# A change to a kernel

A Trainium2 kernel in raw Bass. Each change is traced through the code before it is run; then its result is given, and at the end why.

## The inputs

From the reference program:

~~~python
kernel_name = 'mk_macaron_d2_jaxref_r8_de8af8'
~~~

The reference program's inputs, by name, type and shape:

~~~text
L0_attn_xq: float32 [8, 512, 128]
L0_attn_time_mix_k: float32 [1, 1, 128]
L0_attn_time_mix_v: float32 [1, 1, 128]
L0_attn_time_mix_r: float32 [1, 1, 128]
L0_attn_time_mix_g: float32 [1, 1, 128]
L0_attn_time_decay: float32 [16]
L0_attn_time_faaaa: float32 [16]
L0_attn_W_r: float32 [128, 128]
L0_attn_W_k: float32 [128, 128]
L0_attn_W_v: float32 [128, 128]
L0_attn_W_g: float32 [128, 128]
L0_attn_W_o: float32 [128, 128]
L0_attn_ln_w: float32 [128]
L0_attn_ln_b: float32 [128]
L0_ffn_w_router: float32 [128, 8]
L0_ffn_w_gating: float32 [128, 8]
L0_ffn_w_gate: float32 [8, 128, 512]
L0_ffn_w_up: float32 [8, 128, 512]
L0_ffn_w_down: float32 [8, 512, 128]
L1_attn_w_qkv: float32 [3, 16, 8, 128]
L1_attn_w_o: float32 [128, 128]
L1_ffn_router_w: float32 [8, 128]
L1_ffn_router_b: float32 [8]
L1_ffn_expert_w: float32 [8, 128, 128]
L1_ffn_expert_b: float32 [8, 128]
~~~

## The kernel

This version passes the check below. Parts that the changes do not touch are left out, as marked.

~~~python
from contextlib import ExitStack
import concourse.bass as bass
import numpy as np
from concourse import mybir
F32 = mybir.dt.float32
F16 = mybir.dt.float16
BF16 = mybir.dt.bfloat16
ALU = mybir.AluOpType
ACT = mybir.ActivationFunctionType
AX_X = mybir.AxisListType.X
ds = bass.ds
P = 128
BANK = 512
LN_EPS = 1e-5
GN_EPS = 1e-5
HEAD_DIV = 8.0
# ... lines 17 to 23 stand in the diff
EXP_CAP = 1e30
NB, S, C = 8, 512, 128
SUB = S // P
NS = NB * SUB
E, F = 8, 512
H, K = 16, 8
NG, HG = 4, 4
GC = HG * K
HR = P // HG
# ... lines 33 to 44 left out
    at, out = 0, {}
# ... lines 46 to 49 left out
LIN, LIN_N = columns([("mixed", 4 * C), ("wo_r", C), ("experts", E * C), ("router", E), ("q", C), ("k", C), ("v", C), ("wo_m", C)])
# ... lines 51 to 58 left out
def build(nc, x, ffn_router, ffn_w, lin, col, bias, con, half, big, out):
    with ExitStack() as ctx:
        def sb(name, cols, dt=F32):
            return ctx.enter_context(nc.sbuf_tensor(name, [P, cols], dt))
        def sem(name):
            return ctx.enter_context(nc.semaphore(name))
        psum = ctx.enter_context(nc.psum_tensor("psum", [P, 8 * BANK], F32))
        def bank(i, a=0, b=BANK):
            return psum[:, i * BANK + a:i * BANK + b]
# ... lines 68 to 76 left out
        raw = sb("raw", LIN_N + E * C + E)
# ... lines 78 to 94 left out
        def carve(cols, dt=F32):
            n = cols if dt == F32 else (cols + 1) // 2
            t = scratch[:, place[0]:place[0] + n]
            place[0] += n
            assert place[0] <= limit[0], (place[0], limit[0])
            return t if dt == F32 else t.bitcast(dt)
# ... lines 101 to 148 left out
        y_parts = [carve(S, F16) for _ in range(2)]
        carve_from(ffn_end)
        e_w = [carve(E * C + E, F16) for _ in range(2)]
        bias_w = carve(E * C + E, F16)
        m_w = [carve(4 * C, F16) for _ in range(2)]
        set_end = place[0]
        e_max = carve(SUB)
        e_shift = carve(SUB * E)
        e_exp = carve(SUB * E)
        e_sum = carve(SUB)
# ... lines 159 to 165 stand in the diff
        e_z = [carve(S) for _ in range(2)]
        e_rows = e_z[0].bitcast(F16)
        q_parts = carve(4 * S, F16)
        k_parts = carve(4 * S, F16)
        q_stack = [[t[:, g * S:(g + 1) * S] for g in range(NG)] for t in (carve(NG * S, F16), ffn_u[0][:, 0:NG * S])]
        k_stack = [[t[:, g * S:(g + 1) * S] for g in range(NG)] for t in (carve(NG * S, F16), ffn_u[0][:, NG * S:2 * NG * S])]
        neg_max = [carve(HG * SUB) for _ in range(2)]
        neg_below = carve(HG * SUB)
        max_row = carve(P, F16)
# ... lines 175 to 207 left out
        def stack_tile(t, odd, g, rows=slice(0, P), a=0, n=S):
# ... lines 209 to 211 left out
        ident16 = half_("ident")
# ... lines 213 to 223 left out
        def xseq(t, b, before=0):
# ... lines 225 to 227 left out
        def by(t, n):
            return t.rearrange("p (n c) -> p n c", n=n)
        def over(t, n, c):
            return t.rearrange("p (n o) -> p n o", o=1).to_broadcast([P, n, c])
# ... lines 232 to 248 left out
            "h_lo_ready_by_pool", "h_slot_free")]
        s_acc = sem("expert_added")
        s_ewhi, s_ewlo, s_bhi, s_blo = [sem(n) for n in ("e_w_hi", "e_w_lo", "bias_hi", "bias_lo")]
# ... lines 252 to 260 stand in the diff
        plan, seen = [], dict(F=0, E=0, R=0, M=0)
        for i, kind in enumerate(PHASES):
            plan.append(dict(i=i, kind=kind, n0=i * NS, use=seen[kind], next=PHASES[i + 1:i + 2]))
            seen[kind] += 1
        def splits(f, b):
            return f == 0 and isinstance(b, int) and b == 0
        def next_weights(ph, b):
            return bool(ph["next"]) and isinstance(b, int) and b == NB - 2
        VECTOR_LOWS = 6
        MORE_LOWS = sum(k % 4 != 2 for k in range(VECTOR_LOWS))
        def opens_late(f, b):
            return f == 1 and isinstance(b, int) and b == 0
# ... lines 273 to 282 left out
        def begin(eng, i):
# ... lines 284 to 286 left out
            if before["kind"] == "F":
                eng.wait_ge(s_acc, (before["use"] + 1) * NB * E)
            if before["kind"] == "E":
                eng.wait_ge(s_eadd, (before["use"] + 1) * NS + LEAD)
            if before["kind"] == "R":
                eng.wait_ge(s_rout, NB + 1)
            if before["kind"] == "M":
                eng.wait_ge(s_mout, NB)
# ... lines 295 to 311 left out
        s_yTp, s_yohi, s_yolo, s_mop, s_mout = [sem(n) for n in (
# ... lines 313 to 336 left out
        def _(sp):
# ... lines 338 to 345 left out
            for e in range(E):
# ... lines 347 to 349 left out
                sp.dma_start(raw[:, 3 * F * q:3 * F * (q + 1)], ffn_w[e]).then_inc(s_wraw[q], 16)
# ... lines 351 to 359 left out
            sp.dma_start(raw[:, 0:LIN_N], lin).then_inc(s_lin, 16)
# ... lines 361 to 364 left out
            def x_high(n, b):
                sp.wait_ge(s_xhi, n + SUB)
                sp.dma_start(by(xseq(x_hi, b), SUB), x_halves[:, 0:S], transpose=True).then_inc(s_xturn, 16)
            def x_low(n, b):
                sp.wait_ge(s_xlo, n + SUB)
                sp.dma_start(by(xseq(x_lo, b), SUB), x_halves[:, S:2 * S], transpose=True).then_inc(s_xturn, 16)
            def turn_x(i, b):
                n = plan[i]["n0"] + SUB * b
                x_high(n, b)
                x_low(n, b)
# ... lines 375 to 377 left out
            def rwkv():
                n0 = plan[1]["n0"]
                sp.wait_ge(s_rzero, SUB + 3)
                def load(b, ready, parts, stack, done):
# ... lines 382 to 384 left out
                    for g in range(NG):
                        sp.dma_start(stack_tile(stack, b % 2, g), stack_rows(parts, g)).then_inc(done[g], 16)
# ... lines 387 to 390 left out
                turn_x(1, 2)
# ... lines 392 to 398 left out
                        x_low(n0 + SUB * (b + 3), (b + 3) % NB)
            rwkv()
            begin(sp, 2)
# ... lines 402 to 410 stand in the diff
                sp.wait_ge(s_mset, 2)
                def q_load(b, g):
                    sp.wait_ge(s_mqlo, b + 1)
# ... lines 414 to 449 left out
            for b in range(NB - 1):
                if b + 3 < NB:
                    turn_x(5, b + 3)
                sp.wait_ge(s_eadd, plan[-1]["use"] * NS + SUB * (b + 1) + LEAD)
# ... lines 454 to 459 left out
        def _(pool):
# ... lines 461 to 468 left out
            pool.memset(by(x_hi[:], NB)[:, :, 0:XPAD], 0.0).then_inc(s_pool_const, 1)
            pool.memset(by(x_lo[:], NB)[:, :, 0:XPAD], 0.0).then_inc(s_pool_const, 1)
# ... lines 471 to 474 left out
            def ffn(ph, start, rest):
# ... lines 476 to 495 left out
                def body(b, last):
                    c = c0 + b * CHUNKS
                    for k in range(CHUNKS):
                        if not (last and k + 2 >= CHUNKS):
                            h_low(c + k + 2, (k + 2) % CHUNKS, opens_late(f, b) and k + 2 < CHUNKS)
                        if opens_late(f, b):
                            rwkv(plan[ph["i"] - 1], k)
                        if not f and next_weights(ph, b) and k % 4 == 0 and 0 < k <= 4 * SUB:
                            pool.memset(v_by_head[k // 4 - 1], 0.0).then_inc(s_rzero, 1)
                        if not f and next_weights(ph, b) and k == 20:
                            for t in (r_parts, kr_parts):
                                pool.memset(t[:, (PARTS - 1) * S:PARTS * S], 0.0).then_inc(s_rzero, 1)
                            pool.tensor_scalar(minus, ident16, -W_UP, None, ALU.mult).then_inc(s_rzero, 1)
                        if k == 9 and (not isinstance(b, int) or b < NB - 2 or ph["next"]):
                            prep_rstd(n0 + SUB * b + LEAD)
                        if k == 16 and last:
                            prep_rstd(n0 + SUB * b + LEAD + SUB)
                        if k in (7, 11, 15, 19) and not last:
                            exps(r0 + b + 1, k // 4 - 1)
# ... lines 515 to 522 stand in the diff
                body(NB - 2, False)
                body(NB - 1, True)
            def moe(ph):
                n0, use = ph["n0"], ph["use"]
                t0 = use * NS
# ... lines 528 to 535 left out
                def add(b):
                    pool.wait_ge(s_ez, t0 + SUB * (b + 1) + SUB)
                    pool.tensor_tensor(seq(x_tok, b), seq(x_tok, b), e_z[b % 2], ALU.add).then_inc(s_eadd, SUB)
                if use == 0:
# ... lines 540 to 545 left out
                    for v in v_aug:
                        pool.memset(by(v, SUB * H)[:, :, K:2 * K], 1.0).then_inc(s_mset, 1)
# ... lines 548 to 643 left out
        def _(act):
            def prep_xT(n, b, at=6):
                act.wait_ge(s_xT, n + SUB)
                act.activation(xseq(x_hi, b), prep_psum(at), ACT.Copy).then_inc(s_xhi, SUB)
            def x_upper(n):
# ... lines 649 to 651 left out
                act.activation(x_halves[:, 0:S], x_norm[:], ACT.Copy).then_inc(s_xhi, SUB)
            def ffn(ph, start, rest):
                f, n0 = ph["use"], ph["n0"]
                r0, c0 = f * NB, f * NB * CHUNKS
                def split_weight(e, t):
# ... lines 657 to 659 left out
                    act.activation((ffn_g, ffn_u, ffn_d)[t][0][:, e * F:(e + 1) * F], raw[:, a:a + F], ACT.Copy, scale=W_UP).then_inc(s_whi, 1)
                def silu(c, k):
# ... lines 662 to 664 left out
                    act.activation(gate_act[k % 2], bank(k % 2), ACT.Silu, scale=W_DOWN).then_inc(s_s, 1)
                def h_high(c, k):
                    act.wait_ge(s_h, c + 1)
                    act.wait_ge(s_hfree, c + 1)
                    act.activation(h_hi[k % HSLOTS], h32[k % HSLOTS], ACT.Copy).then_inc(s_hhi, 1)
# ... lines 670 to 677 left out
                def rwkv_positions():
                    act.activation(w_key, decay_neg, ACT.Exp, scale=con_("to_end"))
                    act.activation(w_chunk, decay_row, ACT.Exp, scale=float(P))
                    act.activation(w_query, con_("position"), ACT.Exp, scale=decay_row).then_inc(s_rexp, 1)
                def rwkv_weights(j, k):
                    if k == 7 and j < 2:
                        act.wait_ge(s_rset, 5 + j)
                        act.activation(mix_w[j][0], mixed[j], ACT.Copy).then_inc(s_rwhi, 1)
                    if k == 0 and j == 2:
                        act.activation(r_wo[0], raw_("wo_r"), ACT.Copy, scale=W_UP).then_inc(s_rwhi, 1)
                def late_weights(j, k):
                    n = (E * C + E) // 2
                    c = slice(j % 2 * n, j % 2 * n + n)
                    if k == 0 and j < 2:
                        a = LIN["experts"][0] + c.start
                        act.activation(e_w[0][:, c], raw[:, a:a + n], ACT.Copy, scale=W_UP).then_inc(s_ewhi, 1)
                    if k == 0 and j >= 2:
                        act.activation(bias_w[:, c], bias_raw[:, c], ACT.Copy, scale=W_UP).then_inc(s_bhi, 1)
# ... lines 696 to 702 stand in the diff
                if 1 in start:
                    if f == 0:
                        act.wait_ge(s_fr, 16)
                        act.activation(fr_w[0][:], fr_raw[:], ACT.Copy, scale=W_UP).then_inc(s_frhi, 1)
# ... lines 707 to 732 left out
                def body(b, last):
                    c = c0 + b * CHUNKS
                    for k in range(CHUNKS):
                        if not (last and k + 3 >= CHUNKS):
                            silu(c + k + 3, k + 3)
                        if not (last and k + 2 >= CHUNKS):
                            h_high(c + k + 2, k + 2)
                        if k == 13:
                            x_upper(n0 + SUB * b + LEAD)
                        if k == 21 and last:
                            x_upper(n0 + SUB * b + LEAD + SUB)
                        if splits(f, b) and k == 0:
                            split_weight(2, 0)
                            split_weight(2, 1)
                        if splits(f, b) and k % FC == 1 and k < FC * (E - 2):
                            split_weight(2 + k // FC, 2)
                        if splits(f, b) and k % FC == 3 and k < FC * (E - 3):
                            split_weight(3 + k // FC, 0)
                            split_weight(3 + k // FC, 1)
                        if next_weights(ph, b):
                            if k == 0:
                                act.wait_ge(s_lin, 48)
                                act.wait_ge(s_con, 48)
                            (late_weights if f else rwkv_weights)(k // 8, k % 8)
                        if last and ph["next"] == ("R",):
                            rwkv(plan[ph["i"] + 1], early=k)
                        if opens_late(f, b):
                            rwkv(plan[ph["i"] - 1], late=k)
# ... lines 761 to 767 left out
            def moe(ph, start, rest):
                n0, use = ph["n0"], ph["use"]
                t0, b0 = use * NS, use * NB
                def exps(b):
                    act.wait_ge(s_esh, b + 1)
                    act.activation(e_exp, e_shift, ACT.Exp, scale=W_DOWN).then_inc(s_eexp, 1)
# ... lines 774 to 784 stand in the diff
                    act.wait_ge(s_eadd, SUB * b + SUB)
                    c = slice(k * P, (k + 1) * P)
                    act.activation(e_z[odd][:, c], e_pick[:, c], ACT.Copy, scale=e_prob[odd][:, k:k + 1]).then_inc(s_ez, 1)
                if use == 0 and start:
                    act.wait_ge(s_erows, 3)
                    exps(b0)
                    weights(b0, 0)
                if use and start:
                    b, what = start
                    if what == "exps":
                        exps(b0 + b)
                    if what == "weights":
                        weights(b0 + b, b % 2)
                    if what == "others":
                        others(b0 + b, b % 2, 4 if b else 5)
                    if what == "x high":
                        x_upper(n0 + SUB * b)
                    if what in range(SUB):
                        weigh(t0 + SUB * b + what, b0 + b, what, b % 2)
                if not rest:
# ... lines 805 to 811 stand in the diff
                            attention(plan[ph["i"] - 1], 3, False)
                            weights(b0 + 1, 1)
                        if k == 1 and prep and not (isinstance(b, int) and b == 0):
                            x_upper(n0 + SUB * b + LEAD)
                        if k == 3 and more:
                            others(b0 + b + 1, 1 - odd)
                        if k == 0 and not more and ph["next"] == ("M",):
                            attention(plan[ph["i"] + 1], 1, False)
                        if more or use == 0:
                            weigh(t0 + SUB * b + k, b0 + b, k, odd)
                        if k == 0 and more:
                            exps(b0 + b + 1)
                    if more:
                        weights(b0 + b + 1, 1 - odd)
# ... lines 826 to 833 left out
            def rwkv(ph, early=None, late=None):
# ... lines 835 to 837 left out
                def high(b, at, ready, loaded, parts, done):
# ... lines 839 to 844 left out
                    act.activation(parts, twice(at), ACT.Copy, scale=W_DOWN).then_inc(done, 1)
# ... lines 846 to 849 left out
                def r_low(b, at=PROJ):
                    act.wait_ge(s_rrest, b + 1)
                    act.activation(r_parts[:, 2 * S:3 * S], bank(at), ACT.Copy, scale=W_DOWN).then_inc(s_rlo, 1)
                def k_low(b, at=PROJ):
                    act.wait_ge(s_krest, b + 1)
                    act.activation(kr_parts[:, S:2 * S], bank(at), ACT.Copy, scale=W_DOWN).then_inc(s_klo, 1)
                def values(u, n, at=KV):
                    act.wait_ge(s_kv, u + 1)
                    act.wait_ge(s_av, u + 1)
                    act.activation(own_columns(n), bank(at, C, 2 * C).rearrange("p (g r c) -> p r g c", g=NG, r=HG), ACT.Copy,
                                   scale=W_DOWN).then_inc(s_vbyh, 1)
                def y_copy(b):
# ... lines 862 to 864 left out
                    act.activation(gn_set(b)[1], bank(Y), ACT.Copy, scale=1.0 / HEAD_DIV).then_inc(s_y8, 1)
                def squares(b):
                    if 0 < b < NB - 1:
                        act.wait_ge(s_grb, b)
                    act.activation(gn_set(b)[2], bank(Y), ACT.Square, scale=1.0 / HEAD_DIV).then_inc(s_ysq, 1)
                def gate_silu(b):
                    act.wait_ge(s_gp, b + 1)
                    act.activation(gn_set(b)[3], bank(gn_set(b)[6]), ACT.Silu, scale=W_DOWN).then_inc(s_sg, 1)
                def widen_rstd(b):
                    act.wait_ge(s_grstd, b + 1)
                    g_wide, g_rstd = gn_set(b)[2], gn_set(b)[5]
                    act.activation(by(g_wide, SUB * H), over(g_rstd, SUB * H, K), ACT.Copy).then_inc(s_gwide, 1)
                def y_high(b):
                    act.wait_ge(s_yg, b + 1)
                    act.activation(y_parts[0], gn_set(b)[1], ACT.Copy).then_inc(s_yghi, 1)
# ... lines 880 to 904 left out
                def body(b, before, more):
                    u = SUB * b
                    values(u + 2, 2)
                    if more:
                        r_high(b + 1)
                    if more:
                        r_low(b + 1)
                    values(u + 3, 3)
                    if more:
                        values(u + 4, 0)
                    if before:
                        gate_silu(b - 1)
                        widen_rstd(b - 1)
                    if b + 2 < NB:
                        k_high(b + 2)
                    y_copy(b)
                    if more:
                        values(u + 5, 1)
                    if b + 2 < NB:
                        k_low(b + 2)
                    squares(b)
                    if before:
                        y_high(b - 1)
                    if b + 3 < NB + 2:
                        x_upper(n0 + SUB * (b + 3))
# ... lines 930 to 1086 left out
        def _(dve):
# ... lines 1088 to 1117 left out
            def ffn(ph, start, rest):
# ... lines 1119 to 1272 left out
                def body(b, last):
                    c, q = c0 + b * CHUNKS, q0 + b * E
                    static = isinstance(b, int)
                    first = static and b == 0
# ... lines 1277 to 1345 left out
            def moe(ph, start, rest):
                n0, use = ph["n0"], ph["use"]
                t0, b0 = use * NS, use * NB
                def step(b, k):
                    dve.wait_ge(s_estep, b * E_STEPS + k)
                def route(b):
                    dve.wait_ge(s_elg, b + 1)
                    dve.tensor_reduce(e_max, by(bank(7, 0, SUB * E), SUB), AX_X, ALU.max).then_inc(s_estep, 1)
                    step(b, 1)
                    dve.tensor_tensor(by(e_shift, SUB), by(bank(7, 0, SUB * E), SUB), over(e_max, SUB, E), ALU.subtract).then_inc(s_esh, 1)
                def select(b):
                    dve.wait_ge(s_esh, b + 1)
                    dve.scalar_tensor_tensor(e_rank, e_shift, 0.0, con_("rev_index"), ALU.is_ge, ALU.mult).then_inc(s_estep, 1)
                    step(b, 2)
# ... lines 1360 to 1366 stand in the diff
                    step(b, 4)
                    dve.wait_ge(s_eprob, b)
                    dve.reciprocal(e_rec, e_sum).then_inc(s_erec, 1)
# ... lines 1370 to 1376 stand in the diff
                    dve.wait_ge(s_eprob, b0 + b + 1)
                    x_sub = sub(x_tok, SUB * b + k)
                    dve.scalar_tensor_tensor(x_sub, e_pick[:, k * P:(k + 1) * P], e_prob[b % 2][:, k:k + 1], x_sub, ALU.mult, ALU.add).then_inc(s_elast, 1)
                def statistics(bx):
# ... lines 1381 to 1386 stand in the diff
                if use and start:
                    b, what = start
                    if what == "route":
                        route(b0 + b)
                    if what == "select":
                        select(b0 + b)
                    if what == "invert":
                        invert_sum(b0 + b)
                    if what == "spread":
                        prep_bn(n0 + SUB * b, SUB * b)
                    if what == "statistics":
# ... lines 1398 to 1405 left out
                for b in range(use, NB):
                    more = b < NB - 1
                    for k in range(SUB):
# ... lines 1409 to 1414 left out
                        if k == 0 and b + 3 < last:
                            if b + 3 >= NB:
                                dve.wait_ge(s_eadd, t0 + SUB * (b + 4 - NB) + LEAD)
                            if use:
                                dve.wait_ge(s_mout, b + 4)
# ... lines 1420 to 1428 left out
            def rwkv(ph, early=None, late=None):
                n0 = ph["n0"]
                def r_weighed(b, at=PROJ):
                    dve.wait_ge(s_rhi, b + 1)
                    dve.wait_ge(s_av, SUB * b)
                    dve.tensor_tensor(by(seq(r_decay, b % 2), SUB), by(bank(at), SUB),
                                      w_query.rearrange("p (o i) -> p o i", o=1).to_broadcast([P, SUB, P]), ALU.mult).then_inc(s_rdec, 1)
                def weigh_keys(u, n, at=KV):
# ... lines 1437 to 1440 left out
                    dve.tensor_tensor(by(k_w[n], H), by(bank(at, 0, C), H), over(w_key, H, K), ALU.mult).then_inc(s_kw, 1)
# ... lines 1442 to 1451 left out
                def weigh(u, n):
                    dve.wait_ge(s_attp, u + 1)
                    dve.wait_ge(s_av, u + 3)
                    dve.tensor_tensor(att[n % 2], psum[:, ATT * BANK:(ATT + HG) * BANK], w_intra, ALU.mult).then_inc(s_attw, 1)
# ... lines 1456 to 1493 left out
                def body(b, before, more):
                    static = isinstance(b, int)
                    stats = not static or b + 3 < (NB + 2 if ph["next"] else NB)
                    bx = (b + 3) % NB if static else b + 3
                    u = SUB * b
                    new_state(b, 1)
                    weigh(u + 1, 1)
                    weigh_keys(u + 2, 2)
                    if before:
                        variance(b - 1)
                    if more:
                        r_weighed(b + 1)
                    new_state(b, 2)
                    if before == 2:
                        add(b - 2)
                    weigh(u + 2, 2)
                    if stats:
                        if static and b + 3 >= NB:
                            dve.wait_ge(s_rout, b + 5 - NB)
                        prep_bn(n0 + SUB * b + SUB * 3, SUB * bx)
                    if more:
                        weigh_keys(u + 4, 0)
                    if stats:
                        dve.wait_ge(s_xn, n0 + SUB * b + SUB * 3)
                    weigh(u + 3, 3)
                    if stats:
                        prep_aggr(n0 + SUB * b + SUB * 3, True)
                    if more:
                        new_state(b + 1, 0)
                        weigh(u + 4, 0)
                    if before:
                        normed(b - 1)
                    if more:
                        weigh_keys(u + 5, 1)
                    if before:
                        gated(b - 1)
# ... lines 1530 to 1541 left out
            def attention(ph, start, rest):
# ... lines 1543 to 1549 left out
                def maxima(u, g, n):
# ... lines 1551 to 1556 left out
                    pair = psum[:, 2 * (n % 2) * BANK:2 * (n % 2 + 1) * BANK]
# ... lines 1558 to 1675 left out
        def _(pe):
# ... lines 1677 to 1685 left out
            def three(dst, lhs, rhs, first=True, last=True):
                pe.matmul(dst, lhs[0], rhs[0], start=first, stop=False)
                pe.matmul(dst, lhs[0], rhs[1], start=False, stop=False)
                return pe.matmul(dst, lhs[1], rhs[0], start=False, stop=last)
            def ffn(ph, start, rest):
# ... lines 1691 to 1704 left out
                def gate(c, k, b, first):
                    if not first:
                        pe.wait_ge(s_s, c - 1)
                    three(bank(k % 2), part(ffn_g, k), [xseq(t, b) for t in (x_hi, x_lo)]).then_inc(s_g, 1)
                def up(c, k, b, first):
                    if not first:
                        pe.wait_ge(s_h, c - 1)
                    three(bank(5 + k % 2), part(ffn_u, k), [xseq(t, b) for t in (x_hi, x_lo)]).then_inc(s_u, 1)
# ... lines 1713 to 1757 left out
                def body(b, last):
                    c, q = c0 + b * CHUNKS, q0 + b * E
                    static = isinstance(b, int)
                    for k in range(CHUNKS):
                        kk = k + AHEAD
                        bk = b + kk // CHUNKS
                        if splits(f, b) and kk < CHUNKS and kk % FC == 0:
                            pe.wait_ge(s_wlo, 3 * (kk // FC) + 2)
                        if kk == CHUNKS and not last:
                            x_ready(b + 1)
                        if kk < CHUNKS or not last:
                            gate(c + kk, kk % CHUNKS, bk, False)
                            up(c + kk, kk % CHUNKS, bk, False)
                        if k == 1 and not last:
                            logits(r0 + b + 1, b + 1)
                        if splits(f, b) and k % FC == 0:
                            pe.wait_ge(s_wlo, 3 * (k // FC) + 3)
                        if k % FC == 0 and not (static and b == 0 and f == 0 and k < 2 * FC):
                            pe.wait_ge(s_acc, q + k // FC - 1)
                        if last and k == CHUNKS - 1 and ph["next"] == ("E",):
                            pe.wait_ge(s_s, c + CHUNKS)
                            moe(plan[ph["i"] + 1], True, False)
                        down(c + k, q, k, opens_late(f, b))
                        if last and ph["next"] == ("R",):
                            rwkv(plan[ph["i"] + 1], early=k)
                        if opens_late(f, b):
                            rwkv(plan[ph["i"] - 1], late=k)
# ... lines 1785 to 1789 left out
            def moe(ph, start, rest):
                n0, use = ph["n0"], ph["use"]
                t0, b0 = use * NS, use * NB
                ones = half_("ones")
                def parts(s):
                    return [xsub(t, s) for t in (x_hi, x_lo)]
                def ecols(a, b):
                    return [w[:, a:b] for w in e_w]
                def logits(b, s, n):
                    pe.wait_ge(s_xturn, turned(n))
                    pe.wait_ge(s_esh, b)
                    for q in range(SUB):
                        dst = bank(7, q * E, (q + 1) * E)
# ... lines 1803 to 1831 stand in the diff
                        logits(b0 + b, SUB * b, n0 + SUB * (b + 1))
                    if what == "others":
                        others(b0 + b, 4 if b else 5)
                    if what in range(2 * SUB):
# ... lines 1836 to 1864 stand in the diff
                            attention(plan[ph["i"] + 1], 1, False)
                        if k == 3 and more:
# ... lines 1867 to 1877 stand in the diff
            pe.sem_inc(s_ez, SUB)
            pe.sem_inc(s_eadd, LEAD)
            for s in (s_rout, s_mop):
                pe.sem_inc(s, 1)
            def rwkv(ph, early=None, late=None):
                n0 = ph["n0"]
                def project(dst, j, rhs):
                    w = [[t[:, j * C:(j + 1) * C] for t in mix_w[m]] for m in range(2)]
                    three(dst, w[0], rhs[0], True, False)
                    return three(dst, w[1], rhs[1], False, True)
# ... lines 1888 to 1894 left out
                def r_rest(b, at=PROJ):
                    pe.wait_ge(s_rhi, b + 1)
                    pe.wait_ge(s_rdec, b + 1)
                    pe.matmul(bank(at), minus, r_parts[:, 0:S], start=False, stop=True, skip_group_check=True).then_inc(s_rrest, 1)
# ... lines 1899 to 1901 left out
                def k_rest(b, at=PROJ):
                    pe.wait_ge(s_khi, b + 1)
                    pe.matmul(bank(at), minus, kr_parts[:, 0:S], start=False, stop=True, skip_group_check=True).then_inc(s_krest, 1)
                def weighed_keys(b, n):
                    return (SUB - 1) * b + min(n, SUB - 1)
                def keys_values(u, b, n, at=KV):
# ... lines 1908 to 1911 left out
                    first = C if n == SUB - 1 else 0
# ... lines 1913 to 1915 left out
                    three(bank(at, first, 2 * C), chunk[1], w[1], False, True).then_inc(s_kv, 1)
                def state_product(u, b, n, at=KV):
                    pe.wait_ge(s_vbyh, u + 1)
                    pe.wait_ge(s_kw, weighed_keys(b, n) + 1)
                    for g in range(NG):
                        rows = slice(g * GC, (g + 1) * GC)
                        ins = pe.matmul(bank(at, 2 * C, 3 * C)[rows], k_w[n][:, rows], own_columns(n).rearrange("p r g c -> p g r c"), start=True, stop=True)
                    ins.then_inc(s_stp, 1)
                def scores(u, b, n, odd):
# ... lines 1925 to 1929 left out
                    for g in range(NG):
                        for r in range(HG):
                            rows = slice(r * HR, (r + 1) * HR)
# ... lines 1933 to 1935 left out
                def outputs(u, b, n):
# ... lines 1937 to 1939 left out
                    else:
                        pe.wait_ge(s_state, (SUB - 1) * b + n)
                        pe.wait_ge(s_rdec, b + 1)
                        for g in range(NG):
                            rows = slice(g * GC, (g + 1) * GC)
# ... lines 1945 to 2016 left out
                def body(b, odd, before, prep, more):
                    keys = not isinstance(b, int) or b + 2 < NB
                    u = SUB * b
                    scores(u + 1, b, 1, odd)
                    state_product(u + 1, b, 1)
                    if isinstance(b, int) and b == 0:
                        begin(pe, ph["i"])
                    if more:
                        r_proj(b + 1)
                    keys_values(u + 2, b, 2)
                    if before:
                        gn_var(b - 1)
                    if before == 2:
                        out_proj(b - 2)
                    state_product(u + 2, b, 2)
                    outputs(u, b, 0)
                    scores(u + 2, b, 2, odd)
                    if more:
                        r_rest(b + 1)
                    keys_values(u + 3, b, 3)
                    if before:
                        g_proj(b - 1)
                    if prep:
                        pe.wait_ge(s_rlo, b + (2 if more else 1))
                    if more:
                        keys_values(u + 4, b + 1, 0)
                    scores(u + 3, b, 3, odd)
                    outputs(u + 1, b, 1)
                    outputs(u + 2, b, 2)
                    if more:
                        state_product(u + 4, b + 1, 0)
                    if keys:
                        k_proj(b + 2)
                    if more:
                        scores(u + 4, b + 1, 0, 1 - odd)
                    outputs(u + 3, b, 3)
                    if before:
                        gn_rstd(b - 1)
                    if more:
                        keys_values(u + 5, b + 1, 1)
                    if keys:
                        k_rest(b + 2)
# ... lines 2059 to 2070 left out
            def attention(ph, start, rest):
# ... lines 2072 to 2074 left out
                def parts(b):
                    return [xseq(t, b) for t in (x_hi, x_lo)]
                def q_proj(b, at=7):
                    pe.wait_ge(s_xturn, turned(n0 + SUB * b + SUB))
                    three(bank(at), wq, parts(b)).then_inc(s_mqp, 1)
                def k_proj(b, at=7):
                    three(bank(at), wk, parts(b)).then_inc(s_mkp, 1)
# ... lines 2082 to 2100 left out
                def by_query(u, g, n, odd):
                    first, pieces = query_tile(n)
# ... lines 2103 to 2106 left out
                    for m, (i, k, w, at) in enumerate(pieces):
                        for x in range(2):
                            rows = head(first + x)
                            ins = pe.matmul(bank(2 * (n % 2) + x, at, at + w * P), q_stack[odd][g][rows, i * P:(i + 1) * P],
                                            k_stack[odd][g][rows, k * P:(k + w) * P], start=m == 0, stop=n > 1 and m == len(pieces) - 1,
                                            skip_group_check=True)
# ... lines 2113 to 2140 left out
                def out_proj(b, at=7):
                    pe.wait_ge(s_yolo, b + 1)
                    for n in range(SUB):
                        ins = three(bank(at, n * P, (n + 1) * P), [t[:, n * P:(n + 1) * P] for t in yo], wo)
                    ins.then_inc(s_mop, 1)
                if start == 1:
# ... lines 2147 to 2152 stand in the diff
                    transpose_out(NB - 1, 1, 6)
                if start == 4:
                    out_proj(NB - 1, 6)
                if not rest:
                    return
                nxt = plan[ph["i"] + 1]
                for n in range(2):
                    pe.wait_ge(s_epick, NS + 1 + n)
# ... lines 2161 to 2434 left out
    for name, parts in (("k_hi", (0, 2)), ("k_lo", (1,)), ("q_hi", (0, 1)), ("q_lo", (2,))):
# ... lines 2436 to 2438 left out
    after = np.where(c[None, :] > c[:, None], NEG_BIG, 0.0)
    big = np.concatenate([np.eye(P), after, after.T], axis=1)
    return (np.concatenate([con[n] for n in CON], axis=1), np.concatenate([half[n] for n in HALF], axis=1), big.astype(mybir.dt.np(BF16)))
def lay_out(v):
    def rows(a):
# ... lines 2444 to 2448 left out
    lin = dict(mixed=np.concatenate([v["L0_attn_W_" + n].T for n in "rkvg"], axis=1), wo_r=v["L0_attn_W_o"].T,
               experts=v["L1_ffn_expert_w"].transpose(2, 0, 1).reshape(C, E * C), router=v["L1_ffn_router_w"].T,
# ... lines 2451 to 2471 left out
~~~

## The check

Each version is built for the chip and then run in the instruction-level simulator with its race detector on. The run must end, and the outputs must be finite and agree with the reference within bounds. A version can fail by a data race, a semaphore race, a deadlock, NaN or inf, wrong values, a read of memory that it has not written, or a refusal by the build. The simulator fills memory that was never written with NaN and refuses most reads of bytes that still belong to an earlier tile.

## Change 1, to the kernel above

~~~diff
--- before.py
+++ after.py
@@ -17,7 +17,9 @@
 GATE_TEMP = 0.1
 W_UP = 2.0 ** 6
 W_DOWN = 1.0 / W_UP
-E_OUT = 2.0 ** 15
+E_OUT = 2.0 ** 14
+E_PUSH = 2.0 ** 16 - 2.0 ** 12
+E_GROUP = 32
 M_UP = 2.0 ** 12
 M_DOWN = 1.0 / M_UP
 NEG_BIG = -1e30
@@ -159,7 +161,8 @@
         e_rec = carve(SUB)
         e_rank = carve(SUB * E)
         e_first = carve(SUB)
-        e_not = carve(SUB * E, F16)
+        e_not = raw[:, 0:S // 2].bitcast(F16)
+        e_bias = raw[:, S // 2:S // 2 + BANK // 2].bitcast(F16)
         e_prob = [carve(SUB) for _ in range(2)]
         e_out = [carve(S, F16) for _ in range(2)]
         e_pick = carve(S)
@@ -252,9 +255,19 @@
         s_elg, s_esh, s_eexp, s_erec, s_eprob, s_enot, s_eoutp, s_eout = [sem(n) for n in (
             "e_logits_in_psum", "e_logits_shifted", "e_exp", "e_sum_inverse", "e_prob_ready", "e_not_chosen",
             "e_not_chosen_transposed", "e_not_chosen_rows")]
-        s_erows_in, s_erows = sem("e_rows_loaded"), sem("e_rows_set")
+        s_erows_in, s_erows, s_ebias = sem("e_rows_loaded"), sem("e_rows_set"), sem("e_bias_rows_placed")
         s_estep = sem("e_routing_step")
         E_STEPS = 4
+        def expert_banks(t):
+            if t < 2:
+                return t
+            if t < NS - 3:
+                return (2, 1, 0)[(t - 2) % 3]
+            if t < NS + SUB:
+                return t % 2
+            return (2, 0, 1)[(t - NS - SUB) % 3]
+        def picked_before(t):
+            return 3 + max([s for s in range(t) if expert_banks(s) == expert_banks(t)], default=-1)
         s_ey, s_epick, s_ez, s_eadd = [sem(n) for n in ("e_experts_in_psum", "e_expert_picked", "e_weighted", "e_added")]
         s_elast = sem("last_batch_added")
         s_st = sem("stored")
@@ -402,9 +415,16 @@
             sp.dma_start(e_rows[0:E, :], half[0:E, EXPERT_ROWS:HALF_N]).then_inc(s_erows_in, 16)
             for b in range(2, NB):
                 turn_x(2, b)
-            for b in range(3):
-                turn_x(3, b)
-            for b in range(3, NB):
+            turn_x(3, 0)
+            sp.wait_ge(s_erows, 3)
+            sp.wait_ge(s_blo, 2)
+            for i in range(4):
+                c = slice(i % 2 * BANK, (i % 2 + 1) * BANK)
+                row = i * E_GROUP
+                sp.dma_start(e_bias[row:row + E, :], bias_w[0:E, c]).then_inc(s_ebias, 16)
+                sp.dma_start(e_bias[row + E:row + E + 1, :], bias_w[32:33, c]).then_inc(s_ebias, 16)
+                sp.dma_start(e_bias[row + E + 1:row + E + 2, :], bias_w[64:65, c]).then_inc(s_ebias, 16)
+            for b in range(1, NB):
                 turn_x(3, b)
             turn_x(4, 0)
             def attention():
@@ -515,8 +535,8 @@
                         if k == 24 and splits(f, b):
                             clear_bias()
                         if k == 16 and f and next_weights(ph, b):
-                            for t in e_out:
-                                pool.memset(t, 1.0).then_inc(s_erows, 1)
+                            pool.memset(e_not, 1.0 / E_OUT).then_inc(s_erows, 1)
+                            pool.memset(e_bias, 0.0).then_inc(s_erows, 1)
                 body(0, False)
                 with pool.Fori(1, NB - 2) as b:
                     body(b, False)
@@ -696,7 +716,7 @@
                     if k == 4 and j == 3:
                         act.wait_ge(s_erows_in, 16)
                         act.wait_ge(s_bhi, 2)
-                        act.activation(bias_w[0:E, 0:E * C], e_rows[0:E], ACT.Copy, scale=-E_OUT).then_inc(s_erows, 1)
+                        act.activation(bias_w[0:E, 0:E * C], e_rows[0:E], ACT.Copy, scale=-E_PUSH).then_inc(s_erows, 1)
                     if k == 5 and j == 0:
                         a = LIN["q"][0]
                         act.activation(m_w[0], raw[:, a:a + 4 * C], ACT.Copy, scale=W_UP).then_inc(s_mwhi, 1)
@@ -774,11 +794,11 @@
                 def weights(b, odd):
                     act.wait_ge(s_erec, b + 1)
                     act.activation(e_prob[odd], e_rec, ACT.Copy, scale=0.5 * W_DOWN).then_inc(s_eprob, 1)
-                def others(b, odd, at=4):
+                def others(b, odd, at=6):
                     act.wait_ge(s_eoutp, b + 1)
                     if not isinstance(b, int) or b > 1:
                         act.wait_ge(s_ey, SUB * b - SUB)
-                    act.activation(e_out[odd][0:E, :], bank(at)[0:E], ACT.Copy, scale=E_OUT).then_inc(s_eout, 1)
+                    act.activation(e_out[odd], bank(at), ACT.Copy, scale=E_OUT).then_inc(s_eout, 1)
                 def weigh(t, b, k, odd):
                     act.wait_ge(s_epick, t + 3)
                     act.wait_ge(s_eprob, b + 1)
@@ -805,7 +825,7 @@
                     return
                 if use == 0:
                     begin(act, ph["i"])
-                    others(b0, 0)
+                    others(b0, 0, 4)
                 def body(b, odd, prep, more):
                     for k in range(SUB):
                         if use and isinstance(b, int) and b == 1 and k == 0:
@@ -1360,7 +1380,9 @@
                     dve.tensor_reduce(e_first, by(e_rank, SUB), AX_X, ALU.max).then_inc(s_estep, 1)
                     step(b, 3)
                     dve.wait_ge(s_eoutp, b)
-                    dve.tensor_tensor(by(e_not, SUB), by(e_rank, SUB), over(e_first, SUB, E), ALU.not_equal).then_inc(s_enot, 1)
+                    rank = e_rank.rearrange("p (q o e) -> p q o e", q=SUB, o=1).to_broadcast([P, SUB, P // E_GROUP, E])
+                    first = e_first.rearrange("p (q o c) -> p q o c", q=SUB, o=1).to_broadcast([P, SUB, P // E_GROUP, E])
+                    dve.tensor_tensor(e_not.rearrange("p (q o c) -> p q o c", q=SUB, c=E_GROUP)[:, :, :, 0:E], rank, first, ALU.not_equal).then_inc(s_enot, 1)
                 def invert_sum(b):
                     dve.wait_ge(s_eexp, b + 1)
                     dve.tensor_reduce(e_sum, by(e_exp, SUB), AX_X, ALU.add).then_inc(s_estep, 1)
@@ -1370,7 +1392,8 @@
                 def pick_expert(t, k):
                     dve.wait_ge(s_ey, t + 1)
                     dve.wait_ge(s_ez, t + 1)
-                    experts = psum[:, 2 * (k % 2) * BANK:2 * (k % 2 + 1) * BANK]
+                    at = 2 * expert_banks(t)
+                    experts = psum[:, at * BANK:(at + 2) * BANK]
                     dve.tensor_reduce(e_pick[:, k * P:(k + 1) * P], experts.rearrange("p (e c) -> p c e", e=E), AX_X, ALU.max).then_inc(s_epick, 1)
                 def add_picked(b, k):
                     dve.wait_ge(s_epick, t0 + SUB * b + k + 3)
@@ -1381,6 +1404,7 @@
                     dve.wait_ge(s_xn, n0 + SUB * bx)
                     prep_aggr(n0 + SUB * bx, True)
                 if use == 0 and start:
+                    dve.wait_ge(s_erows, 3)
                     route(b0)
                     select(b0)
                     invert_sum(b0)
@@ -1803,29 +1827,35 @@
                         pe.matmul(dst, ones, bias_w[:, E * C:E * C + E], start=True, stop=False)
                         ins = three(dst, parts(s + q), ecols(E * C, E * C + E), False)
                     ins.then_inc(s_elg, 1)
-                def products(t, s, k, halves=range(2)):
-                    pe.wait_ge(s_epick, t + 1)
+                def products(t, s, halves=range(2)):
+                    pe.wait_ge(s_epick, picked_before(t))
                     for half_of in halves:
                         a = half_of * BANK
-                        three(bank(2 * (k % 2) + half_of), parts(s), ecols(a, a + BANK), True, False)
-                def bias_and_others(b, k, odd):
-                    if k == 0:
+                        three(bank(2 * expert_banks(t) + half_of), parts(s), ecols(a, a + BANK))
+                def bias_and_others(b, tiles, odd):
+                    if 0 in tiles:
                         pe.wait_ge(s_eout, b + 1)
-                    for half_of in range(2):
-                        a = half_of * BANK
-                        ins = pe.matmul(bank(2 * (k % 2) + half_of), e_out[odd][:, k * P:(k + 1) * P], bias_w[:, a:a + BANK], start=False, stop=True)
-                    ins.then_inc(s_ey, 1)
-                def others(b, at=4):
+                        if b == 0:
+                            pe.wait_ge(s_ebias, 12 * 16)
+                    for i, k in enumerate(tiles):
+                        for half_of in range(2):
+                            rows = slice((2 * i + half_of) * E_GROUP, (2 * i + half_of + 1) * E_GROUP)
+                            ins = pe.matmul(bank(2 * expert_banks(b * SUB + k) + half_of), e_out[odd][rows, k * P:(k + 1) * P], e_bias[rows, :],
+                                            start=False, stop=True, skip_group_check=True)
+                        ins.then_inc(s_ey, 1)
+                def others(b, at=6):
                     pe.wait_ge(s_enot, b + 1)
                     pe.wait_ge(s_eout, b)
+                    if b == NB + 2:
+                        pe.wait_ge(s_mout, NB)
                     for k in range(SUB):
-                        ins = pe.matmul(bank(at, k * P, (k + 1) * P)[0:E], e_not[:, k * E:(k + 1) * E], ident16, start=True, stop=True)
+                        ins = pe.matmul(bank(at, k * P, (k + 1) * P), e_not[:, k * P:(k + 1) * P], ident16, start=True, stop=True)
                     ins.then_inc(s_eoutp, 1)
                 if use == 0 and start:
                     pe.wait_ge(s_ewlo, 2)
                     pe.wait_ge(s_blo, 2)
                     logits(b0, 0, n0 + LEAD)
-                    products(t0, 0, 0)
+                    products(t0, 0)
                 if use and start:
                     b, what = start
                     if what == "logits":
@@ -1836,29 +1866,32 @@
                         k = what // 2
                         if k < 2:
                             pe.wait_ge(s_p1used, QT * UNITS + 1 + k)
-                        products(t0 + SUB * b + k, SUB * b + k, k, (what % 2,))
+                        products(t0 + SUB * b + k, SUB * b + k, (what % 2,))
                     if what in ("bias 0", "bias 1", "bias 2", "bias 3"):
-                        bias_and_others(b0 + b, int(what[-1]), b % 2)
+                        bias_and_others(b0 + b, (int(what[-1]),), b % 2)
                 if not rest:
                     return
                 if use == 0:
-                    others(b0)
+                    others(b0, 4)
                     pe.wait_ge(s_acc, 2 * NB * E - 1)
-                    products(t0 + 1, 1, 1, (0,))
-                    bias_and_others(b0, 0, 0)
+                    products(t0 + 1, 1, (0,))
+                    bias_and_others(b0, (0,), 0)
                     begin(pe, ph["i"])
-                    products(t0 + 1, 1, 1, (1,))
-                    bias_and_others(b0, 1, 0)
+                    products(t0 + 1, 1, (1,))
+                    bias_and_others(b0, (1,), 0)
                 def body(b, odd, first, more):
                     nx, sx = n0 + SUB * b + LEAD, SUB * b + LEAD
                     for k in range(SUB):
                         if not (first and k < 2):
-                            products(t0 + b * SUB + k, b * SUB + k, k)
-                            if use and isinstance(b, int) and b == 1 and k == 0:
+                            products(t0 + b * SUB + k, b * SUB + k)
+                            if use and b == 1 and k == 0:
                                 attention(plan[ph["i"] - 1], 3, False)
-                            if use and isinstance(b, int) and b == 1 and k == 1:
+                            if use and b == 1 and k == 1:
                                 attention(plan[ph["i"] - 1], 4, False)
-                            bias_and_others(b0 + b, k, odd)
+                            if not more:
+                                bias_and_others(b0 + b, (k,), odd)
+                            elif k % 2:
+                                bias_and_others(b0 + b, (k - 1, k), odd)
                         if k == (1 if first else 0) and more:
                             logits(b0 + b + 1, sx - SUB, nx)
                         if k == 0 and not more and ph["next"] == ("M",):
@@ -1867,11 +1900,8 @@
                             others(b0 + b + 1)
                 if use == 0:
                     body(0, 0, True, True)
-                body(1, 1, False, True)
-                with pe.Fori(1, NB // 2 - 1) as pair:
-                    for odd in range(2):
-                        body(2 * pair + odd, odd, False, True)
-                body(NB - 2, 0, False, True)
+                for b in range(1, NB - 1):
+                    body(b, b % 2, False, True)
                 body(NB - 1, 1, False, False)
             pe.sem_inc(s_hfree, HSLOTS)
             pe.sem_inc(s_epick, 2)
@@ -2147,6 +2177,7 @@
                     for c, n in ((s_p1used, 2), (s_p2exp, 2), (s_p2, SCORED), (s_pvq, USED)):
                         pe.sem_inc(c, n)
                     pe.wait_ge(s_mwlo, 1)
+                    pe.wait_ge(s_epick, NS - 3)
                     q_proj(0, 5)
                     k_proj(0, 4)
                 if start == 3:
~~~

### Trace

1. Hunks in order.
- Constants: `E_OUT` halves, `E_PUSH` and `E_GROUP` are new.
- `e_not` and the new `e_bias` are laid over `raw[:, 0:512]`.
- `s_ebias`, `expert_banks` and `picked_before` are new; expert tiles now rotate over three bank pairs (0-1, 2-3, 4-5).
- SP copies bias rows to `e_bias` with 12 DMAs between `turn_x(3, 0)` and `turn_x(3, 1)`.
- Pool sets `e_not` and `e_bias` in place of `e_out`.
- ACT scales rows by `-E_PUSH`; `others` reads all of bank 6 and writes all of `e_out`.
- DVE writes `e_not` through a four-group broadcast, and picks from the rotated pair.
- PE: `products` closes its group, `bias_and_others` uses 32-row operands and pairs two tiles, `others` moves to bank 6, and the loop is unrolled.
- Attention `start == 1` gains a wait on `s_epick`.

2. Does the arithmetic stay in range? `e_not` holds 1, 0 or 2^-14, the smallest normal fp16. The transpose times 2^14 gives 16384, 0 or 1. `E_PUSH` is 65536 - 4096 = 61440, below 65504. The product is about -1.007e9 against -1.074e9 before: an unchosen expert still loses the max, and the chosen one gets 0. The range is sound.

3. Is the layout consistent? `e_not[:, k*128:(k+1)*128]` has groups of 32, eight choices followed by 24 constants. After transposition, rows 0-7 of each group hold choices and rows 8-31 hold 1. `e_bias` group i takes half i % 2: push rows at 0-7, `bias_w` row 32 at row 8, row 64 at row 9, and memset zeros at 10-31. `bias_and_others` uses group 2i + half_of, so its half agrees. The loads of rows 32 and 64 of `bias_raw`, from which ACT writes those rows of `bias_w`, are left out, so their content is not decided by the printed lines.

4. Are the DVE operands legal? The views are [P, 4, 4, 8]: three free dimensions besides the partition, the 3-D pattern form. Rank steps are 8, 0, 1; output steps are 128, 32, 1. Shapes match.

5. Who owns `raw[:, 0:512]`? `mixed` is 4 * 128 = 512 columns. `mixed` is consumed for RWKV during f = 0, while the late weights read `experts` and `q`, beyond column 512. The memsets come at f = 1, b = 6, k = 16. Overlap closed.

6. Is `e_bias` ordered? SP waits `s_erows` 3, which counts two memsets and the ACT row write; ACT waited `s_bhi` 2 before it. SP also waits `s_blo` 2. PE waits 12 * 16 = 192, the full total, before batch 0. DVE waits `s_erows` 3 before `select`. Does SP block others? `turn_x(3, 0)` precedes the wait; the row writes occur at b = 6, k = 16 and 28, and need no later phase-3 turn. No cycle appears there.

7. Pair rotation in the first MoE: tiles 0, 1 use pairs 0, 1; tile 2 pair 2; 3 pair 1; 4 pair 0; 5 pair 2. PE adds 2 to `s_epick`, so tile s picked means 3 + s, exactly `picked_before`. Tile 5 waits 5, tile 2 picked. Its bias was issued with (2, 3) at k = 3. Tile 7 waits 7, tile 4 picked, whose bias went out with (4, 5). Tile 27 uses pair 1, 28 pair 0, 29 pair 1: wait 30, tile 27 picked, bias issued at batch 6's k = 3. Tiles 28-31 get biases singly. No circular wait.

8. Second MoE: 32-35 use pairs 0, 1, 0, 1; 36 pair 2, 37 pair 0 (prior 34), 38 pair 1 (prior 35), 39 pair 2 (prior 36). The bias pair (36, 37) precedes product 39. Tiles 60-63 are single. Closed on picks.

9. Do the row groups collide in PSUM? The Trainium skill's PSUM page forbids different row tiles writing one bank together. In a pair, groups 0-3 target four different banks, and the preceding products use all 128 rows. Start False adds because the products set the bits in all columns; the skill says matmuls complete in program order.

10. Bank 4 at the first MoE: `others(b0, 4)` is read by ACT, and `bias_and_others(b0, (0,), 0)` waits `s_eout` 1 before product 2 writes banks 4 and 5. `begin(pe, ...)` also waits for all FFN adds. Closed.

11. Bank 6: `others(b)` waits `s_eout` b, so the earlier ACT copy is complete. At batch 10, the new `s_mout` wait of NB guards `out_proj(NB - 1, 6)`. Attention's `q_proj(0, 5)` and `k_proj(0, 4)` wait `s_epick` 29, tile 26 picked, the last user of pair 2. Closed.

12. Does product 36 overwrite bank 4 while ACT reads it? The start pieces place `others` for batch 9 in bank 4. Product 36 waits only `picked_before(36)` = 3 + 26 = 29, met long before. Its `s_eout` wait of 10 comes later, in the paired bias. An earlier PE wait on a later ACT result would order them; the attention schedule is left out. The same holds for attention's last use of bank 5.

13. Does the delayed bias of tile 36 stall DVE? Old order: product 36, attention 3, bias 36, product 37, attention 4. Now bias 36 follows attention 4, whose `out_proj` waits `s_yolo` 8. If the low half of y is made behind `pick_expert(36)` on DVE, a cycle forms. ACT runs attention 3 before `weigh(36)`, so its part is free; the DVE lines there are left out. `logits` of batch 2 also moved before bias 36, yet its x turn comes from `turn_x(5, 2)`, before SP's loop starting at `turn_x(5, 3)`.

14. Remaining: ACT overwrites `e_out[odd]` after `s_ey` 4b - 4, covering batch b - 2's last tile, and constants in rows 8-31 are rewritten each time by the full copy. DVE rewrites `e_not` only after `s_eoutp` b. Both close.

15. No printed line establishes a failure. The riskiest new access is product 36 in banks 4-5 straight after the attention phase, with the delayed bias 36 next; their closing lines are not printed. The pick waits, the 192-count wait and the `s_mout` wait close the visible hazards. The forecast is a pass, with a PSUM race and then a deadlock as the leading alternatives.

Verdict before the run: it passes the check (chance of passing: 66 in 100).

### Result

The version failed with a data race.

~~~text
PsumBankConflict: PSUM bank conflict (core 0): Activation READ(psum) and the earlier PE WRITE(psum) both use PSUM bank 4, partitions 0-31, and nothing orders them: the earlier instruction is PE instruction #14203 and engine Activation is only synchronized with PE instructions through #14200.
Prior Instruction I-23164 :  PE Matmult out=[dt.float32@psum_set+2048:[[4096, 128], [1, 512]]] in=[dt.float16@scratch_set+10880:[[52880, 128], [1, 512]], dt.float16@x_lo_set+544:[[4224, 128], [1, 128]]] start_tensor_calc=False stop_tensor_calc=True tile_size=(128, 128) tile_position=(0, 0) 
Current Instruction I-5846 : ACT Activation wait:S[e_experts_in_psum]>=32 out=[dt.float16@scratch_set+15752:[[52880, 128], [1, 512]]] in=[dt.float32@psum_set+2048:[[4096, 128], [1, 512]], 0, 16384, 0] func=ActivationFunctionType.Copy  update:S[e_not_chosen_rows]++1
~~~

## Trying a fix

Step 12 found it. Activation `I-5846`, with wait 32 and scale 16384, is `others(9, 1, 4)`; PE #14203 is product 36's third matmul in bank 4, and Activation is synchronized only through #14200. Product 36 must wait `s_eout` 10 itself, which also covers bank 5.

~~~diff
--- before.py
+++ after.py
@@ -1830,4 +1830,6 @@
                 def products(t, s, halves=range(2)):
                     pe.wait_ge(s_epick, picked_before(t))
+                    if t == NS + SUB:
+                        pe.wait_ge(s_eout, NB + 2)
                     for half_of in halves:
                         a = half_of * BANK
~~~

The tenth `s_eout` increment comes from the reading copy itself, so product 36 follows it. Activation's knowledge of PE stops at #14200, ahead of product 36, so the copy needs nothing behind the new wait and no cycle should arise from it. The main remaining risk is hidden: bias 36 now follows attention 4, and if DVE makes the low half of y behind its pick of tile 36, a deadlock would show next. Chance of passing: 73 in 100.

The patched version passed the check.

The run confirms that ordering product 36 behind the tenth `s_eout` removes the race and brings no deadlock; the patched version was not run on a chip. It cures the fault. PE gives up starting product 36, and attention part 3 behind it, during ACT's copy. ACT's copy of `others(8)` out of bank 5 was already ordered, because `others(9)` on PE waits `s_eout` 9. Attention's own last use of bank 5 is in left-out lines.

## Why change 1 failed

The rule is that two engines' accesses to the same quadrant of a PSUM bank must be ordered, so a TensorE write that reuses the bank must come after the other engine's last read there. Product 36's wait on the pick of tile 26 does not do that. Before the change `bank(2 * (k % 2) + half_of)` kept products in banks 0 to 3. A chip could be harmed too (not run): the Trainium skill's PSUM page says an overlap in one bank and quadrant raises a collision with mostly wrong reads, and an earlier product would replace the choices.

The trace in hindsight. Step 12 asked the right question and had the right numbers. It then relied on a supposed wait: "An earlier PE wait on a later ACT result would order them". No printed wait supported it: the `s_eout` wait in `others` on PE is `pe.wait_ge(s_eout, b)`, which is 9, and attention parts 3 and 4 come after product 36. Step 10 had closed the first MoE precisely because a bias with `s_eout` preceded the first product in pair 2; the same comparison for batch 9 finds none. Step 8's "Closed on picks" covered expert tiles only, not the transposed choices that share bank 4. Step 15's claim that the pick waits, the 192-count wait and the `s_mout` wait "close the visible hazards" is false: none of them orders product 36 after ACT's copy, the hazard that step 12 had left open.

The deadlock feared in step 13 is not there: the patched version keeps the delayed bias (36, 37) after attention 4 and runs to the end.

To carry over. When a change rotates accumulators over more PSUM banks, check the first tile in each newly used bank against every other user of that bank, and make sure that a user on another engine has its last read ordered before the first matmul; a wait placed only before the later accumulating one comes too late.
